# A change to a kernel

A Trainium2 kernel in raw Bass. Each change is traced through the code before it is run; then its result is given, and at the end why.

## The inputs

From the reference program:

~~~python
kernel_name = 'mk_early_fusion_d2_tok_img768_r4_3024fa'
~~~

The reference program's inputs, by name, type and shape:

~~~text
x: float32 [16, 3, 128, 128]
txt: float32 [16, 32, 192]
L0_tok_ln_weight: float32 [3840]
L0_tok_ln_bias: float32 [3840]
L0_tok_proj_weight: float32 [192, 3840]
L0_tok_proj_bias: float32 [192]
L0_attn_W_reduce: float32 [192, 96]
L0_attn_b_reduce: float32 [96]
L0_attn_W_qkv: float32 [96, 288]
L0_attn_b_qkv: float32 [288]
L0_attn_W_proj: float32 [96, 192]
L0_attn_b_proj: float32 [192]
L0_ffn_w_router: float32 [192, 8]
L0_ffn_wi: float32 [8, 192, 768]
L0_ffn_wo: float32 [8, 768, 192]
L1_attn_w_qkv: float32 [576, 192]
L1_attn_w_proj: float32 [192, 192]
L1_attn_b_proj: float32 [192]
L1_ffn_slot_params: float32 [192, 8, 4]
L1_ffn_scale: float32 []
L1_ffn_W_down: float32 [8, 192, 24]
L1_ffn_b_down: float32 [8, 24]
L1_ffn_W_up: float32 [8, 24, 192]
L1_ffn_b_up: float32 [8, 192]
~~~

## The kernel

This version passes the check below. Parts that the changes do not touch are left out, as marked.

~~~python
from contextlib import ExitStack
import concourse.bass as bass
from concourse import mybir
ALU = mybir.AluOpType
ACT = mybir.ActivationFunctionType
F32 = mybir.dt.float32
AX_X = mybir.AxisListType.X
B, C, IMG, PATCH = 16, 3, 128, 16
SIDE = IMG // PATCH
IMG_TOK = SIDE * SIDE
TXT_TOK = 32
N = IMG_TOK + TXT_TOK
D = 192
HD = D // 2
PAIRS = B // 2
PATCH_DIM = PATCH * PATCH * 5 * C
K_IN = C * PATCH * PATCH
K_HALO = C * 4 * PATCH
KT_IN = K_IN // 128
KT = KT_IN + 2
HALO2 = K_HALO - 128
W_TILES = 5 * KT_IN + 1
C1, HEADS0, HDIM0, SEGS = 96, 12, 8, 4
SEG = N // SEGS
GRP = 4
NGRP = HEADS0 // GRP
PADSEG = 32
SCALE0 = float(HDIM0) ** -0.5
E, F = 8, 768
S = 2 * N
CAP = int(2 * 1.25 * S / E)
PADCAP = 64
FT = F // 128
SLOTS = PAIRS * CAP
NS, PS_, HS = 8, 4, 24
NP = NS * PS_
LN_EPS = 1e-5
L1_EPS = 1e-12
L2_EPS = 1e-6
TINY = 1e-18
CONSTS = [("ident", 128), ("ones", 128), ("tri", 96), ("l1mask", 96), ("iota", CAP), ("vmask", 32),
# ... lines 42 to 46 left out
CONST_W = _at
def build(nc, xin, xhalo, txt, wtok, wtok2, lnw, lnb, tokbias, consts, wred, bred, wqkv0, bqkv0, wproj0, bproj0,
          wrouter, wi, wo, wq1, wkv1, wproj1, bproj1, slots, lscale, wdown, bdown, wup, bup, out):
    with ExitStack() as ctx:
        def sb(name, shape, dt=F32):
            return ctx.enter_context(nc.sbuf_tensor("sb_" + name, shape, dt))
        sems = {}
        def sem(name):
            if name not in sems:
                sems[name] = ctx.enter_context(nc.semaphore(name))
            return sems[name]
        PS = ctx.enter_context(nc.psum_tensor("banks", [128, 8, 512], F32))
        cst = sb("cst", [128, CONST_W])
        def const(name, rows=128):
            a, w = CONST_AT[name]
            return cst[0:rows, a:a + w]
# ... lines 63 to 71 left out
        x_k = shared2[:, 0:nx].rearrange("k (q t n) -> k q t n", q=2, t=KT)
        x_sq = shared2[:, nx:2 * nx].rearrange("k (q t n) -> k q t n", q=2, t=KT)
        w_eff = shared2[:, 2 * nx:2 * nx + KT * (D + 1)].rearrange("k (t n) -> k t n", t=KT)
        tok_bias = sb("tok_bias", [128, D])
# ... lines 76 to 87 left out
        mv = sb("mv", [N, 4, 2])
        rs_tmp = sb("rs_tmp", [128, 8, 4])
        rs = sb("rs", [128, 4])
        xn = sb("xn", [N, 4, D])
# ... lines 92 to 116 left out
        comb = shared3[:, 0:4 * E * PADCAP].rearrange("t (q p e c) -> t q p e c", q=2, p=2, e=E)
        xeT = shared2[0:HD].rearrange("k (a e g c) -> k a e g c", a=2, e=E, g=PAIRS)
        wi_sl = sb("wi_sl", [HD, 2, 2, F])
        wo_sl = sb("wo_sl", [128, 2, FT, D])
        hidT = shared4[:].rearrange("f (q t s) -> f q t s", q=2, t=FT)
        e_out = shared[:].rearrange("s (g e) d -> s g e d", g=PAIRS)
        combT = sb("combT", [128, 2, 2, E // 2, N])
        w_q1 = sb("w_q1", [HD, 2, D])
# ... lines 125 to 145 left out
        cmb = sb("cmb", [N, 2, 4, NP])
        c_st = sb("c_st", [N, 3, 4])
        cmbT = sb("cmbT", [128, 4, N])
        dspT = sb("dspT", [128, 2, N])
        d_st = sb("d_st", [128, 3])
        dsp = sb("dsp", [N, 4 * NP])
        x_tT = shared3[:, 0:2 * B * NP].rearrange("k (a s) -> k a s", a=2)
        hidS = shared4[0:HD, 4608:4608 + 2 * B * NP].rearrange("k (a s) -> k a s", a=2)
        y_t = shared2[:, 0:4 * D].rearrange("s (j d) -> s j d", j=4)
        Y_BANK = (4, 5, 6, 0)
        DONE = ((0, 3), (3, 4))
        ident = const("ident")
        ones = const("ones")
        def stand(eng):
            eng.sem_inc(sem("carried_" + ("ve" if eng is nc.vector else "pe")), 1)
        def flip(dst, src):
            rows = src.shape[0]
            return nc.tensor.transpose(dst, src, ident[0:rows, 0:rows])
        block = ctx.enter_context(nc.Block())
        @block.sync
        def _(sp):
            sp.dma_start(cst[:], consts).then_inc(sem("cst_in"), 16)
            sp.dma_start(ln_w[:], lnw).then_inc(sem("lnwb_in"), 16)
            sp.dma_start(ln_b[:], lnb).then_inc(sem("lnwb_in"), 16)
            sp.dma_start(tok_bias[:], tokbias.partition_broadcast(128)).then_inc(sem("tokbias_in"), 16)
            for c in range(3):
                a, b = c * 10, (c + 1) * 10 + (c == 2)
                sp.dma_start(w_tok[:, a:b], wtok[:, a:b]).then_inc(sem(f"wtok_in{c}"), 16)
            sp.dma_start(w_tok2[:], wtok2).then_inc(sem("wtok2_in"), 16)
            sp.dma_start(h[IMG_TOK:N], txt.rearrange("b t d -> t b d")).then_inc(sem("txt_in"), 16)
            for q in range(2):
                sp.dma_start(x_k[:, q, 0:KT - 1], xin[q]).then_inc(sem(f"x_in{q}"), 16)
                sp.dma_start(x_k[0:HALO2, q, KT - 1], xhalo[q]).then_inc(sem(f"x_in{q}"), 16)
            with sp.Fori(1, PAIRS // 2) as i:
                for q in range(2):
                    sp.wait_ge(sem("tok_ps"), i * 2 + (q - 1))
                    sp.dma_start(x_k[:, q, 0:KT - 1], xin[bass.ds(i * 2 + q, 1)]).then_inc(sem(f"x_in{q}"), 16)
                    sp.dma_start(x_k[0:HALO2, q, KT - 1], xhalo[bass.ds(i * 2 + q, 1)]).then_inc(sem(f"x_in{q}"), 16)
            n = 0
            for dst, src in [(w_red[:], wred), (b_red[:], bred), (w_qkv0[:], wqkv0), (b_qkv0[:], bqkv0),
                             (w_proj0[:], wproj0), (b_proj0[:], bproj0.partition_broadcast(N)),
                             (w_router[:], wrouter)]:
                sp.dma_start(dst, src).then_inc(sem("attn0_in"), 16)
            for dst, src in [(w_q1[:], wq1), (w_kv1[:], wkv1), (w_proj1[:], wproj1),
                             (b_proj1[:], bproj1.partition_broadcast(N)), (slot_raw[:], slots),
                             (l_scale[:], lscale.partition_broadcast(HD)), (w_down[:], wdown), (b_down[:], bdown),
                             (w_up[:], wup), (b_up[:], bup)]:
                sp.dma_start(dst, src).then_inc(sem("layer1_in"), 16)
            with sp.Fori(0, E // 2) as i:
                for q in range(2):
                    sp.wait_ge(sem("eo_ps"), i * 4 + 2 * q + 2)
                    sp.dma_start(wi_sl[:, q], wi[bass.ds(i * 2 + q, 1)]).then_inc(sem(f"wexp_in{q}"), 16)
                    sp.dma_start(wo_sl[:, q], wo[bass.ds(i * 2 + q, 1)]).then_inc(sem(f"wexp_in{q}"), 16)
            out_v = out.rearrange("b t d -> t b d")
            for b in range(0, B, 4):
                sp.wait_ge(sem("y_added"), b + 4)
                sp.dma_start(out_v[:, b:b + 4], h[:, b:b + 4]).then_inc(sem("stored"), 16)
            sp.wait_ge(sem("stored"), 16 * (B // 4))
        @block.gpsimd
        def _(gp):
            gp.wait_ge(sem("cst_in"), 16)
            gp.tensor_copy(w_eff[:, :, D], const("mult")).then_inc(sem("mult_ready"), 1)
            gp.memset(qT[:], 0.0).then_inc(sem("pads_zero"), 1)
            gp.memset(h_all[:, 0:4], 0.0).then_inc(sem("pads_zero"), 1)
            gp.memset(h_all[:, B + 4:B + 8], 0.0).then_inc(sem("pads_zero"), 1)
            gp.wait_ge(sem("w_eff"), KT)
            gp.wait_ge(sem("bias_row_ps"), 1)
            gp.memset(shared[:], 0.0).then_inc(sem("pads_zero"), 1)
            gp.wait_ge(sem("attn0_in"), 16 * 7)
            def keep_normalized(i):
                gp.wait_ge(sem("r_xn"), i * 4 + 4)
                gp.tensor_copy(xn2_all[:, bass.ds(i * 4, 4), :], xnr[:]).then_inc(sem("r_kept"), 1)
            with gp.Fori(0, B // 4) as i:
                gp.wait_ge(sem("a_xn"), i * 4 + 4)
                for p in range(4):
                    hp = h_all[:, bass.ds(i * 4 + (4 + p), 1), :]
                    gp.tensor_tensor(hp, hp, b_proj0[:].unsqueeze(1), ALU.add).then_inc(sem("h_biased"), 1)
                keep_normalized(i)
            keep_normalized(B // 4)
            with gp.Fori(0, PAIRS // 2) as i:
                for q in range(2):
                    gp.wait_ge(sem("disp_ps"), i * 4 + 2 * q + 2)
                    if q == 0:
                        gp.wait_ge(sem("r_kept"), B // 4 + 1)
                    gp.tensor_copy(x_disp[:, q], xn2[:, bass.ds(i * 4 + 2 * q, 2), :]).then_inc(sem("xdisp"), 1)
            gp.wait_ge(sem("layer1_in"), 16 * 10)
            gp.wait_ge(sem("xeT"), 2 * PAIRS + 4)
            gp.memset(shared3[:], 0.0).then_inc(sem("pads_zero"), 1)
            with gp.Fori(0, B // 4) as i:
                gp.wait_ge(sem("b_xn"), i * 4 + 4)
                for p in range(4):
                    hp = h[:, bass.ds(i * 4 + p, 1), :]
                    gp.tensor_tensor(hp, hp, b_proj1[:].unsqueeze(1), ALU.add).then_inc(sem("h_biased"), 1)
        @block.tensor
        def _(pe):
            pe.sem_inc(sem("disp_ps"), 4)
            pe.sem_inc(sem("eo_ps"), 4)
            pe.sem_inc(sem("b_h"), 2)
            pe.wait_ge(sem("lnwb_in"), 32)
            for t in range(W_TILES):
                if t % 10 == 0 and t < 30:
                    pe.wait_ge(sem(f"wtok_in{t // 10}"), 16)
                nc.tensor.matmul(PS[:, 0, 0:D], ln_b[:, t:t + 1].to_broadcast([128, 128]), w_tok[:, t],
                                 start=(t == 0), stop=False)
            pe.wait_ge(sem("wtok2_in"), 16)
            nc.tensor.matmul(PS[:, 0, 0:D], ln_b[0:HALO2, W_TILES:W_TILES + 1].to_broadcast([HALO2, 128]), w_tok2[:],
                             start=False, stop=True).then_inc(sem("bias_row_ps"), 1)
            pe.wait_ge(sem("w_eff"), KT)
            for t in range(KT):
                rows = 128 if t < KT - 1 else HALO2
                mm = nc.tensor.matmul(PS[:, 1, 0:D], ones[0:rows], w_eff[0:rows, t, 0:D], start=(t == 0), stop=(t == KT - 1))
            mm.then_inc(sem("col_sum_ps"), 1)
            pe.wait_ge(sem("mult_ready"), 1)
            with pe.Fori(0, PAIRS // 2) as i:
                for q in range(2):
                    pe.wait_ge(sem(f"x_in{q}"), i * 32 + 32)
                    pe.wait_ge(sem("tok_mid"), i * 2 + q + 1)
# ... lines 263 to 271 left out
                    mm.then_inc(sem("tok_ps"), 1)
            pe.wait_ge(sem("attn0_in"), 16 * 7)
            pe.wait_ge(sem("pads_zero"), 4)
            def route_products(i):
# ... lines 276 to 284 left out
                for q in range(2):
                    pe.wait_ge(sem("r_xnT"), i * 2 + q + 1)
                    for p in range(2):
                        for kh in range(2):
                            mm = nc.tensor.matmul(PS[0:N, 4 * q + 3, 4 * N + p * E:4 * N + (p + 1) * E],
                                                  xnT[:, q, kh, p * N:(p + 1) * N], w_router[:, kh],
                                                  start=(kh == 0), stop=(kh == 1))
                    mm.then_inc(sem("r_logit_ps"), 1)
            with pe.Fori(0, B // 4) as i:
                for q in range(2):
                    pe.wait_ge(sem("a_xn"), i * 4 + 2 * q + 2)
                    for p in range(2):
                        for kh in range(2):
                            mm = flip(PS[0:HD, 4 * q, (kh * 2 + p) * N:(kh * 2 + p + 1) * N],
                                      xn[:, 2 * q + p, kh * HD:(kh + 1) * HD])
                    mm.then_inc(sem("a_xnT_ps"), 1)
                for q in range(2):
# ... lines 302 to 377 left out
            with pe.Fori(0, PAIRS // 2) as i:
                for q in range(2):
# ... lines 380 to 382 left out
                    for dh in range(2):
# ... lines 384 to 387 left out
                        mm.then_inc(sem("disp_ps"), 1)
            pe.wait_ge(sem("xeT"), 2 * PAIRS + 4)
            with pe.Fori(0, E // 2) as i:
                for q in range(2):
# ... lines 392 to 413 left out
            def turn_comb(i):
                for q in range(2):
                    for p in range(2):
                        pe.wait_ge(sem("comb"), i * 4 + 2 * q + p + 1)
                        for ep in range(E // 2):
                            mm = flip(PS[:, 4 * q + p, ep * N:(ep + 1) * N],
                                      comb[:, q, p, 2 * ep:2 * ep + 2].rearrange("t e c -> t (e c)"))
                        mm.then_inc(sem("combT_ps"), 1)
            def combine(i):
                for q in range(2):
                    for p in range(2):
                        pe.wait_ge(sem("combT"), i * 4 + 2 * q + p + 1)
                        for ep in range(E // 2):
                            mm = nc.tensor.matmul(PS[0:N, 4 * q + 2, p * D:(p + 1) * D], combT[:, q, p, ep],
                                                  e_out[:, bass.ds(i * 2 + q, 1), ep].rearrange("s g d -> s (g d)"),
                                                  start=(ep == 0), stop=(ep == E // 2 - 1))
                    mm.then_inc(sem("moe_ps"), 1)
# ... lines 431 to 483 left out
            LAST = B // 4 - 1
# ... lines 485 to 537 left out
            def soft_hidden(j):
                pe.wait_ge(sem("s_xtT"), j + 1)
                for mh in range(2):
                    for kh in range(2):
                        mm = nc.tensor.matmul(PS[0:HD, (1, 7)[mh], j * 128:(j + 1) * 128], w_down[:, kh, mh * HD:(mh + 1) * HD],
                                              x_tT[:, kh, j * 128:(j + 1) * 128], start=(kh == 0), stop=(kh == 1))
                mm.then_inc(sem("s_hid_ps"), 1)
            def slot_outputs(j):
                if j >= 2:
                    pe.wait_ge(sem("s_yt"), j - 1)
                for mh in range(2):
                    mm = nc.tensor.matmul(PS[:, 2 + j % 2, 0:D], hidS[:, mh, j * 128:(j + 1) * 128], w_up[:, mh],
                                          start=(mh == 0), stop=(mh == 1))
                mm.then_inc(sem("s_yt_ps"), 1)
            def token_outputs(b):
                j, p = b // 4, b % 4
                pe.wait_ge(sem("s_yt"), j + 1)
                if b >= 4:
                    pe.wait_ge(sem("y_added"), b - 3)
                rows = slice(p * NP, (p + 1) * NP)
                nc.tensor.matmul(PS[0:N, Y_BANK[b % 4], 0:D], cmbT[rows, j], y_t[rows, j], start=True,
                                 stop=True).then_inc(sem("s_y_ps"), 1)
# ... lines 560 to 577 left out
        def _(act):
            def rsqrt_seed(var, tmp, dst, eps, done):
                nc.scalar.activation(tmp, var, ACT.Ln, bias=eps).then_inc(sem("act_ln"), 1)
                act.wait_ge(sem("act_ln"), done)
                return nc.scalar.activation(dst, tmp, ACT.Exp, scale=-0.5)
            act.sem_inc(sem("xeT"), 4)
            act.sem_inc(sem("hidT"), 2)
            eps = eps_col[:, 0:1]
            act.preload_act_table_set("natural_log_exp_and_others")
            act.wait_ge(sem("eps_ready"), 2)
            with act.Fori(0, PAIRS // 2) as i:
                for q in range(2):
                    act.wait_ge(sem(f"x_in{q}"), i * 32 + 32)
                    nc.scalar.activation(x_sq[:, q, 0:KT - 1], x_k[:, q, 0:KT - 1], ACT.Square)
                    nc.scalar.activation(x_sq[0:HALO2, q, KT - 1], x_k[0:HALO2, q, KT - 1], ACT.Square).then_inc(sem("x_sq"), 1)
                    act.wait_ge(sem("tok_var"), i * 2 + q + 1)
                    rsqrt_seed(tok_stat[:, 3:4], tok_stat[:, 4:5], tok_stat[:, 5:6], eps,
                               i * 2 + q + 1).then_inc(sem("tok_seed"), 1)
            LN0 = PAIRS
            act.wait_ge(sem("attn0_in"), 16 * 7)
            act.wait_ge(sem("pads_zero"), 4)
            def norm_seed(i):
                act.wait_ge(sem("a_mv"), i * 4 + 4)
                rsqrt_seed(mv[:, :, 1], rs_tmp[0:N, 0], rs_tmp[0:N, 1], eps[0:N],
                           i * 2 + LN0 + 1).then_inc(sem("a_seed"), 1)
            def route_seed(i):
                act.wait_ge(sem("r_mv"), i * 4 + 4)
                rsqrt_seed(mv[:, :, 1], rs_tmp[0:N, 0], rs_tmp[0:N, 1], eps[0:N],
                           i * 2 + LN0 + 2).then_inc(sem("r_seed"), 1)
            def route_drain(i):
                for q in range(2):
                    act.wait_ge(sem("r_xnT_ps"), i * 2 + q + 1)
                    nc.scalar.copy(xnT[:, q].rearrange("k a t -> k (a t)"), PS[0:HD, 4 * q + 3, 0:4 * N]
                                   ).then_inc(sem("r_xnT"), 1)
                for q in range(2):
                    act.wait_ge(sem("r_logit_ps"), i * 2 + q + 1)
                    nc.scalar.copy(logits_all[:, bass.ds(i * 4 + 2 * q, 2), :],
                                   PS[0:N, 4 * q + 3, 4 * N:4 * N + 2 * E].rearrange("t (p e) -> t p e", p=2)
                                   ).then_inc(sem("r_logit"), 1)
            norm_seed(0)
            with act.Fori(0, B // 4) as i:
                for q in range(2):
                    act.wait_ge(sem("a_xnT_ps"), i * 2 + q + 1)
                    nc.scalar.copy(xnT[:, q].rearrange("k a t -> k (a t)"), PS[0:HD, 4 * q, 0:4 * N]).then_inc(sem("a_xnT"), 1)
                for q in range(2):
                    act.wait_ge(sem("a_xr_ps"), i * 2 + q + 1)
                    nc.scalar.activation(xrT[:, q], PS[0:C1, 4 * q + 1, 0:2 * N], ACT.Identity, bias=b_red[:]
                                         ).then_inc(sem("a_xrT"), 1)
                for q in range(2):
                    nc.scalar.activation(xr_rep[:, q], PS[0:C1, 4 * q + 1, 0:2 * N].rearrange("c (a t) -> c a t", t=SEG)
                                         .unsqueeze(2).to_broadcast([C1, 2 * SEGS, GRP, SEG]), ACT.Identity, bias=b_red[:]
                                         ).then_inc(sem("a_xrT"), 1)
                route_seed(i)
                for q in range(2):
                    act.wait_ge(sem("a_kexp"), i * 2 + q + 1)
                    nc.scalar.activation(qT[:, q, :, :, 0:SEG],
                                         PS[0:C1, 4 * q, 0:2 * N].rearrange("c (p s t) -> c p s t", p=2, s=SEGS),
                                         ACT.Identity, bias=b_qkv0[:, 0:1]).then_inc(sem("a_qT"), 1)
                for q in range(2):
                    act.wait_ge(sem("a_sub"), i * 2 + q + 1)
                    nc.scalar.activation(prob[:, q], prob[:, q], ACT.Exp, scale=SCALE0).then_inc(sem("a_exp"), 1)
                route_drain(i)
                norm_seed(i + 1)
                for q in range(2):
                    for p in range(2):
# ... lines 643 to 645 left out
                for q in range(2):
                    act.wait_ge(sem("a_oT_ps"), i * 2 + q + 1)
                    nc.scalar.activation(oT[:, q], PS[0:C1, 4 * q + 1, 0:2 * N], ACT.Identity, bias=b_qkv0[:, 2:3]
                                         ).then_inc(sem("a_oT"), 1)
            route_seed(B // 4)
# ... lines 651 to 653 left out
            nc.scalar.activation(r_e[:, 1], r_e[:, 0], ACT.Exp).then_inc(sem("r_exp"), 1)
            with act.Fori(0, PAIRS // 2) as i:
                for q in range(2):
                    for dh in range(2):
# ... lines 658 to 661 left out
            act.wait_ge(sem("slot_ss"), 1)
            rsqrt_seed(slot_s[:, 0], slot_s[:, 1], slot_s[:, 2], 0.0, LN1).then_inc(sem("slot_seed"), 1)
            with act.Fori(0, E // 2) as i:
                for q in range(2):
# ... lines 666 to 670 left out
            def drain_comb(i):
                for q in range(2):
                    for p in range(2):
                        act.wait_ge(sem("combT_ps"), i * 4 + 2 * q + p + 1)
                        nc.scalar.copy(combT[:, q, p].rearrange("s e t -> s (e t)"), PS[:, 4 * q + p, 0:E // 2 * N]
                                       ).then_inc(sem("combT"), 1)
            def linear_seed(i):
                act.wait_ge(sem("b_mv"), i * 4 + 4)
                rsqrt_seed(mv[:, :, 1], rs_tmp[0:N, 0], rs_tmp[0:N, 1], eps[0:N], i + LN1 + 1).then_inc(sem("b_seed"), 1)
            def drain_inputs(i):
                for q in range(2):
                    act.wait_ge(sem("b_xnT_ps"), i * 2 + q + 1)
                    nc.scalar.copy(xnT[:, q].rearrange("k a t -> k (a t)"), PS[0:HD, 4 * q + 3, 0:4 * N]
                                   ).then_inc(sem("b_xnT"), 1)
            def drain_keys(i):
                for q in range(2):
                    for p in range(2):
                        act.wait_ge(sem("b_kv"), i * 4 + 2 * q + p + 1)
                        nc.scalar.activation(abs_k[:, q, p], PS[0:N, 4 * q + p, 0:D], ACT.Abs).then_inc(sem("b_absk"), 1)
                    act.wait_ge(sem("b_q_ps"), i * 2 + q + 1)
                    nc.scalar.copy(q1T[:, q].rearrange("k a t -> k (a t)"), PS[0:HD, 4 * q + 2, 0:4 * N]).then_inc(sem("b_q1T"), 1)
            def drain_outputs(i):
                for q in range(2):
                    act.wait_ge(sem("b_oT_ps"), i * 2 + q + 1)
                    nc.scalar.copy(o1T[:, q].rearrange("k p a t -> k (p a t)"), PS[0:HD, 4 * q, 0:4 * N]
                                   ).then_inc(sem("b_o1T"), 1)
            def soft_seed(j):
                act.wait_ge(sem("s_var"), 2 * j + 2)
                rsqrt_seed(soft_st[:, 0:2], soft_st[:, 2:4], soft_st[:, 4:6], 0.0, LN2 + j + 1).then_inc(sem("s_seed"), 1)
            def soft_drain(j):
                act.wait_ge(sem("s_dsp_ps"), j + 1)
                if j > 0:
                    act.wait_ge(sem("s_xt_ps"), j)
                nc.scalar.copy(dsp[:], PS[0:N, 5, 0:128]).then_inc(sem("s_dsp"), 1)
                act.wait_ge(sem("s_cmbT_ps"), j + 1)
                nc.scalar.copy(cmbT[:, j], PS[:, 6, 0:N]).then_inc(sem("s_cmbT"), 1)
            def soft_drain_inputs(j):
                act.wait_ge(sem("s_xt_ps"), j + 1)
                nc.scalar.copy(x_tT[:, :, j * 128:(j + 1) * 128], PS[0:HD, 5, 128:384].rearrange("k (a s) -> k a s", a=2)
                               ).then_inc(sem("s_xtT"), 1)
            LAST = B // 4 - 1
# ... lines 712 to 742 left out
            def soft_gelu(part):
                a, b = DONE[part]
                act.wait_ge(sem("s_hid_ps"), b)
                for mh in range(2):
                    nc.scalar.activation(hidS[:, mh, a * 128:b * 128], PS[0:HD, (1, 7)[mh], a * 128:b * 128], ACT.Gelu,
                                         bias=b_down[:, mh:mh + 1]).then_inc(sem("s_gelu"), 1)
# ... lines 749 to 753 left out
        def _(ve):
            def refine(var, eps, seed, t, dst, base, per, i, k):
                def tick(ins, j):
                    ins.then_inc(sem("dve_newton"), 1)
                    ve.wait_ge(sem("dve_newton"), i * (4 * per) + (base + 4 * k + j))
                tick(ve.scalar_tensor_tensor(t[0], var, eps, seed, ALU.add, ALU.mult), 1)
                tick(ve.tensor_tensor(t[1], t[0], seed, ALU.mult), 2)
                tick(ve.tensor_scalar(t[2], t[1], -0.5, 1.5, ALU.mult, ALU.add), 3)
                tick(ve.tensor_tensor(dst, t[2], seed, ALU.mult), 4)
            ve.sem_inc(sem("e_out"), 4)
            ve.memset(eps_col[:, 0:1], LN_EPS).then_inc(sem("eps_ready"), 1)
            ve.memset(eps_col[:, 1:2], 0.0).then_inc(sem("eps_ready"), 1)
            ve.wait_ge(sem("lnwb_in"), 32)
            ve.wait_ge(sem("wtok_in0"), 16)
            n = 0
            for t in range(KT - 1):
                shifts = range(5 * t, 5 * t + 5) if t < KT_IN else range(5 * t, 5 * t + 1)
                for k in shifts:
                    if k in (10, 20):
                        ve.wait_ge(sem(f"wtok_in{k // 10}"), 16)
                    dst = w_eff[:, t, 0:D]
                    if k == shifts[0]:
                        ins = ve.tensor_scalar(dst, w_tok[:, k], ln_w[:, k:k + 1], None, ALU.mult)
                    else:
                        ve.wait_ge(sem("fold"), n)
                        ins = ve.scalar_tensor_tensor(dst, w_tok[:, k], ln_w[:, k:k + 1], dst, ALU.mult, ALU.add)
                    if k == shifts[-1]:
                        ins.then_inc(sem("w_eff"), 1)
                    else:
                        ins.then_inc(sem("fold"), 1)
                        n += 1
            ve.wait_ge(sem("wtok2_in"), 16)
            ve.tensor_scalar(w_eff[0:HALO2, KT - 1, 0:D], w_tok2[:], ln_w[0:HALO2, W_TILES:W_TILES + 1], None,
                             ALU.mult).then_inc(sem("w_eff"), 1)
            ve.wait_ge(sem("bias_row_ps"), 1)
            ve.wait_ge(sem("tokbias_in"), 16)
            ve.tensor_tensor(bias_row[:], PS[:, 0, 0:D], tok_bias[:], ALU.add).then_inc(sem("bias_row"), 1)
            ve.wait_ge(sem("col_sum_ps"), 1)
            ve.tensor_copy(col_sum[:], PS[:, 1, 0:D]).then_inc(sem("bias_row"), 1)
            ve.wait_ge(sem("bias_row"), 2)
            ve.sem_inc(sem("tok_mid"), 2)
            st = tok_stat
            with ve.Fori(0, PAIRS // 2) as i:
                for q in range(2):
                    ps = PS[:, 2 + q]
                    ve.wait_ge(sem("tok_ps"), i * 2 + q + 1)
                    ve.tensor_scalar(st[:, 0:1], ps[:, D:D + 1], -1.0 / PATCH_DIM, None, ALU.mult).then_inc(sem("tok_m"), 1)
                    ve.tensor_scalar(st[:, 1:2], ps[:, 200:201], 1.0 / PATCH_DIM, None, ALU.mult).then_inc(sem("tok_m"), 1)
                    ve.wait_ge(sem("tok_m"), i * 6 + q * 3 + 2)
                    ve.tensor_tensor(st[:, 2:3], st[:, 0:1], st[:, 0:1], ALU.mult).then_inc(sem("tok_m"), 1)
                    ve.wait_ge(sem("tok_m"), i * 6 + q * 3 + 3)
                    ve.tensor_tensor(st[:, 3:4], st[:, 1:2], st[:, 2:3], ALU.subtract).then_inc(sem("tok_var"), 1)
                    ve.scalar_tensor_tensor(tok_mid[:], col_sum[:], st[:, 0:1], ps[:, 0:D], ALU.mult, ALU.add
                                            ).then_inc(sem("tok_mid"), 1)
                    ve.wait_ge(sem("tok_seed"), i * 2 + q + 1)
                    refine(st[:, 3:4], LN_EPS, st[:, 5:6], [st[:, 6:7], st[:, 7:8], st[:, 8:9]], st[:, 9:10], 0, 2, i, q)
                    ve.wait_ge(sem("tok_mid"), i * 2 + q + 3)
                    for p in range(2):
                        rows = slice(p * IMG_TOK, (p + 1) * IMG_TOK)
                        ve.scalar_tensor_tensor(h[0:IMG_TOK, bass.ds(i * 4 + 2 * q + p, 1), :].rearrange("t b d -> t (b d)"),
                                                tok_mid[rows], st[rows, 9:10], bias_row[rows], ALU.mult, ALU.add
                                                ).then_inc(sem("h_tok"), 1)
            NW0 = 4 * PAIRS
            def moments(i, np_, name, base, per, at=4):
                stand(ve)
                for p in range(np_):
                    ve.bn_stats(stat6[:, p], h_all[:, bass.ds(i * np_ + (at + p), 1), :].rearrange("t b d -> t (b d)")
                                ).then_inc(sem("stat6"), 1)
                for p in range(np_):
                    ve.wait_ge(sem("stat6"), i * per + (base + p + 1))
                    stand(ve)
                    ve.bn_aggr(mv[:, p], stat6[:, p]).then_inc(sem(name + "_mv"), 1)
            def normalize(i, np_, name, dst, scale, at=4):
                for p in range(np_):
                    ve.tensor_scalar(dst[:, p], h_all[:, bass.ds(i * np_ + (at + p), 1), :].rearrange("t b d -> t (b d)"),
                                     mv[:, p, 0:1], scale[0:N, p:p + 1], ALU.subtract, ALU.mult).then_inc(sem(name), 1)
            tmp4 = [rs_tmp[0:N, 2], rs_tmp[0:N, 3], rs_tmp[0:N, 4]]
            ve.wait_ge(sem("txt_in"), 16)
            ve.wait_ge(sem("h_tok"), B)
            ve.wait_ge(sem("attn0_in"), 16 * 7)
            hm = const("headmask", C1).unsqueeze(2).to_broadcast([C1, GRP, 2 * N])
            vm = const("vmask", GRP * SEG)
            every_key = [128, NGRP, 2 * GRP, SEG]
            def norm_rest(i):
                ve.wait_ge(sem("a_seed"), i + 1)
                refine(mv[:, :, 1], LN_EPS, rs_tmp[0:N, 1], tmp4, rs[0:N], NW0, 2, i, 0)
                normalize(i, 4, "a_xn", xn, rs)
            def route_moments(i):
                moments(i, 4, "r", 4, 8, at=0)
            def route_norm(i):
                ve.wait_ge(sem("r_seed"), i + 1)
                refine(mv[:, :, 1], LN_EPS, rs_tmp[0:N, 1], tmp4, rs[0:N], NW0, 2, i, 1)
                normalize(i, 4, "r_xn", xnr, rs, at=0)
            ve.wait_ge(sem("pads_zero"), 4)
            moments(0, 4, "a", 0, 8)
            norm_rest(0)
            with ve.Fori(0, B // 4) as i:
                route_moments(i)
                for q in range(2):
                    ve.wait_ge(sem("a_qk_ps"), i * 2 + q + 1)
                    ve.scalar_tensor_tensor(k_exp[:, q], PS[0:C1, 4 * q, 2 * N:4 * N].unsqueeze(1).to_broadcast([C1, GRP, 2 * N]),
                                            b_qkv0[:, 1:2], hm, ALU.add, ALU.mult).then_inc(sem("a_kexp"), 1)
                route_norm(i)
                for q in range(2):
                    for p in range(2):
# ... lines 859 to 863 left out
                for q in range(2):
# ... lines 865 to 869 left out
                    ve.tensor_tensor(pr, s_ps, smax[:, q].unsqueeze(3).to_broadcast(every_key), ALU.subtract
                                     ).then_inc(sem("a_sub"), 1)
                moments(i + 1, 4, "a", 0, 8)
                for q in range(2):
                    pr = prob[:, q].rearrange("q g p (h k) -> q g (p h) k", k=SEG)
# ... lines 875 to 881 left out
                ve.wait_ge(sem("a_xnT_ps"), i * 2 + 2)
                norm_rest(i + 1)
                for q in range(2):
                    ve.wait_ge(sem("a_proj_ps"), i * 2 + q + 1)
# ... lines 886 to 895 left out
            def wide(x):
                return x.unsqueeze(2).to_broadcast([N, B, E])
            step = [0]
            def then(ins):
                step[0] += 1
                ins.then_inc(sem("r_step"), 1)
                ve.wait_ge(sem("r_step"), step[0])
            rev = const("rev", N).unsqueeze(1).to_broadcast([N, B, E])
            ve.wait_ge(sem("r_logit"), PAIRS + 2)
            then(ve.tensor_reduce(r_top[:, 0], logits[:], AX_X, ALU.max))
            ve.tensor_tensor(r_e[:, 0], logits[:], wide(r_top[:, 0]), ALU.subtract).then_inc(sem("r_shift"), 1)
            def pick(src, best, tmp, dst):
                then(ve.tensor_tensor(tmp, src, wide(best), ALU.is_equal))
                then(ve.tensor_tensor(tmp, tmp, rev, ALU.mult))
                then(ve.tensor_reduce(r_top[:, 1], tmp, AX_X, ALU.max))
                return ve.tensor_tensor(dst, tmp, wide(r_top[:, 1]), ALU.is_equal)
# ... lines 912 to 930 left out
            def place(b):
                return slot_of[:, bass.ds(b, 1), :].rearrange("t b e -> t (b e)").unsqueeze(2).to_broadcast([N, E, CAP])
# ... lines 933 to 961 left out
            def build_comb(i):
                for q in range(2):
                    for p in range(2):
                        cm = comb[:, q, p, :, 0:CAP]
                        b = i * 4 + (2 * q + p)
                        ve.tensor_tensor(cm, iota, place(b), ALU.is_equal).then_inc(sem("comb_hot"), 1)
                        ve.wait_ge(sem("comb_hot"), i * 4 + 2 * q + p + 1)
                        g = gate_of[:, bass.ds(b, 1), :].rearrange("t b e -> t (b e)").unsqueeze(2).to_broadcast([N, E, CAP])
                        ve.tensor_tensor(cm, cm, g, ALU.mult).then_inc(sem("comb"), 1)
# ... lines 971 to 984 left out
            def add_combined(i):
                for q in range(2):
                    ve.wait_ge(sem("moe_ps"), i * 2 + q + 1)
                    hp = h[:, bass.ds(i * 4 + 2 * q, 2), :]
                    ve.tensor_tensor(hp, hp, PS[0:N, 4 * q + 2, 0:2 * D].rearrange("t (p d) -> t p d", p=2), ALU.add
                                     ).then_inc(sem("moe_h"), 1)
                ve.wait_ge(sem("moe_h"), i * 2 + 2)
                moments(i, 4, "b", 2 * B + 8, 4)
                ve.wait_ge(sem("b_seed"), i + 1)
                refine(mv[:, :, 1], LN_EPS, rs_tmp[0:N, 1], tmp4, rs[0:N], NW1, 1, i, 0)
                normalize(i, 4, "b_xn", xn, rs)
# ... lines 996 to 1023 left out
            def add_projected(i):
                for q in range(2):
                    ve.wait_ge(sem("b_proj_ps"), i * 2 + q + 1)
                    ve.wait_ge(sem("h_biased"), i * 4 + (B + 4))
                    hp = h[:, bass.ds(i * 4 + 2 * q, 2), :]
                    ve.tensor_tensor(hp, hp, PS[0:N, 4 * q + 1, 0:2 * D].rearrange("t (p d) -> t p d", p=2), ALU.add
                                     ).then_inc(sem("b_h"), 1)
            def soft_rows(j):
                ve.wait_ge(sem("b_h"), 2 * j + 4)
                moments(j, 4, "s", 3 * B + 8, 4)
                ve.wait_ge(sem("s_mv"), j * 4 + 4)
                ve.tensor_scalar(soft_st[:, 0], mv[:, :, 1], LN_EPS, None, ALU.add).then_inc(sem("s_var"), 1)
                ve.tensor_scalar(soft_st[:, 1], mv[:, :, 1], TINY, None, ALU.max).then_inc(sem("s_var"), 1)
                ve.wait_ge(sem("s_var"), 2 * j + 2)
                ve.wait_ge(sem("s_seed"), j + 1)
                refine(soft_st[:, 0:2], 0.0, soft_st[:, 4:6],
                       [soft_st[:, 6:8], soft_st[:, 8:10], soft_st[:, 10:12]], soft_st[:, 2:4], NW2, 1, j, 0)
                def tick(ins, k):
                    ins.then_inc(sem("s_scale"), 1)
                    ve.wait_ge(sem("s_scale"), j * 5 + k)
# ... lines 1044 to 1071 left out
            LAST = B // 4 - 1
# ... lines 1073 to 1089 left out
            def keep_own(part):
                a, b = DONE[part]
                for mh in range(2):
                    ve.wait_ge(sem("s_gelu"), 2 * part + mh + 1)
                    hv = hidS[:, mh, a * 128:b * 128].rearrange("k (b n s) -> k b n s", n=NS, s=PS_)
                    own = upm[:, mh * NS:(mh + 1) * NS].unsqueeze(1).unsqueeze(3).to_broadcast([HD, (b - a) * 4, NS, PS_])
                    ve.tensor_tensor(hv, hv, own, ALU.mult).then_inc(sem("s_hidm"), 1)
            def add_up_bias(j):
                ve.wait_ge(sem("s_yt_ps"), j + 1)
                ve.tensor_tensor(y_t[:, j], PS[:, 2 + j % 2, 0:D], b_up[:], ALU.add).then_inc(sem("s_yt"), 1)
            def add_soft(b):
                ve.wait_ge(sem("s_y_ps"), b + 1)
                ve.tensor_tensor(h[:, b], h[:, b], PS[0:N, Y_BANK[b % 4], 0:D], ALU.add).then_inc(sem("y_added"), 1)
# ... lines 1103 to 1111 left out
def constants():
# ... lines 1113 to 1119 left out
    c["iota"] = np.tile(np.arange(CAP), (128, 1))
    c["vmask"] = (r[:GRP * SEG, None] // SEG == r[None, :32] // HDIM0)
    c["upmask"] = np.concatenate([(r[:HD, None] // HS + mh * 4 == r[None, :NS]) for mh in range(2)], axis=1)
    c["rev"] = np.tile(E - np.arange(E), (128, 1))
# ... lines 1124 to 1126 left out
    m[:KT_IN] = np.tile((1 + inner[:, None] + inner[None, :]).reshape(-1), C).reshape(KT_IN, 128)
# ... lines 1128 to 1135 left out
def halo(t):
    import numpy as np
    return np.concatenate([t[..., 1:-1, 0], t[..., 1:-1, -1], t[..., 0, 1:-1], t[..., -1, 1:-1]], axis=-1)
def kernel(**inputs):
# ... lines 1140 to 1143 left out
    P = PATCH
# ... lines 1145 to 1151 left out
    xin = allk[:(KT - 1) * 128].reshape(KT - 1, 128, PAIRS, 128).transpose(2, 1, 0, 3)
    xhalo = allk[(KT - 1) * 128:].reshape(HALO2, PAIRS, 128).transpose(1, 0, 2)
    def fold(t):
        t = t.reshape(-1, P, P, 5, C).transpose(3, 4, 1, 2, 0)
        win = np.zeros((5, C, P + 2, P + 2, t.shape[-1]), np.float32)
        for s, (dy, dx) in enumerate([(0, 0), (0, -1), (0, 1), (-1, 0), (1, 0)]):
            win[s, :, 1 + dy:1 + dy + P, 1 + dx:1 + dx + P] = t[s]
        inn = win[:, :, 1:-1, 1:-1].reshape(5, KT_IN, 128, -1).transpose(2, 1, 0, 3).reshape(128, 5 * KT_IN, -1)
        ring = [win[1][:, 1:-1, 0], win[2][:, 1:-1, -1], win[3][:, 0, 1:-1], win[4][:, -1, 1:-1]]
        ring = np.stack(ring, 1).reshape(K_HALO, -1)
        return np.concatenate([inn, ring[:128, None]], 1), ring[128:]
    wtok, wtok2 = fold(v["L0_tok_proj_weight"])
    def columns(t):
        a, b = fold(t[None])
        out = np.zeros((128, W_TILES + 1), np.float32)
        out[:, :W_TILES] = a[..., 0]
        out[:HALO2, W_TILES] = b[:, 0]
        return out
    def halves(w):
        return w.reshape(2, HD, -1).transpose(1, 0, 2)
    wqkv1 = v["L1_attn_w_qkv"].T
    arrays = {
# ... lines 1174 to 1187 left out
        "bup": np.tile(np.repeat(v["L1_ffn_b_up"], PS_, axis=0), (4, 1)),
# ... lines 1189 to 1191 left out
    for name, a in arrays.items():
        a = np.ascontiguousarray(a)
        feeds[f"in_{name}"] = a
        args[name] = nc.dram_tensor(f"in_{name}", a.shape, F32, kind="ExternalInput").ap()
    args["out"] = nc.dram_tensor("out_0", (B, N, D), F32, kind="ExternalOutput").ap()
# ... lines 1197 to 1200 left out
~~~

## The check

Each version is built for the chip and then run in the instruction-level simulator with its race detector on. The run must end, and the outputs must be finite and agree with the reference within bounds. A version can fail by a data race, a semaphore race, a deadlock, NaN or inf, wrong values, a read of memory that it has not written, or a refusal by the build. The simulator fills memory that was never written with NaN and refuses most reads of bytes that still belong to an earlier tile.

## Change 1, to the kernel above

~~~diff
--- before.py
+++ after.py
@@ -152,6 +152,7 @@
         x_tT = shared3[:, 0:2 * B * NP].rearrange("k (a s) -> k a s", a=2)
         hidS = shared4[0:HD, 4608:4608 + 2 * B * NP].rearrange("k (a s) -> k a s", a=2)
         y_t = shared2[:, 0:4 * D].rearrange("s (j d) -> s j d", j=4)
+        W_CHUNKS = (0, 5, 15, 25, W_TILES)
         Y_BANK = (4, 5, 6, 0)
         DONE = ((0, 3), (3, 4))
         ident = const("ident")
@@ -164,28 +165,26 @@
         block = ctx.enter_context(nc.Block())
         @block.sync
         def _(sp):
-            sp.dma_start(cst[:], consts).then_inc(sem("cst_in"), 16)
             sp.dma_start(ln_w[:], lnw).then_inc(sem("lnwb_in"), 16)
             sp.dma_start(ln_b[:], lnb).then_inc(sem("lnwb_in"), 16)
-            sp.dma_start(tok_bias[:], tokbias.partition_broadcast(128)).then_inc(sem("tokbias_in"), 16)
-            for c in range(3):
-                a, b = c * 10, (c + 1) * 10 + (c == 2)
+            for c, (a, b) in enumerate(zip(W_CHUNKS, W_CHUNKS[1:])):
                 sp.dma_start(w_tok[:, a:b], wtok[:, a:b]).then_inc(sem(f"wtok_in{c}"), 16)
             sp.dma_start(w_tok2[:], wtok2).then_inc(sem("wtok2_in"), 16)
+            sp.dma_start(cst[:], consts).then_inc(sem("cst_in"), 16)
+            sp.dma_start(tok_bias[:], tokbias.partition_broadcast(128)).then_inc(sem("tokbias_in"), 16)
             sp.dma_start(h[IMG_TOK:N], txt.rearrange("b t d -> t b d")).then_inc(sem("txt_in"), 16)
             for q in range(2):
                 sp.dma_start(x_k[:, q, 0:KT - 1], xin[q]).then_inc(sem(f"x_in{q}"), 16)
                 sp.dma_start(x_k[0:HALO2, q, KT - 1], xhalo[q]).then_inc(sem(f"x_in{q}"), 16)
-            with sp.Fori(1, PAIRS // 2) as i:
-                for q in range(2):
-                    sp.wait_ge(sem("tok_ps"), i * 2 + (q - 1))
-                    sp.dma_start(x_k[:, q, 0:KT - 1], xin[bass.ds(i * 2 + q, 1)]).then_inc(sem(f"x_in{q}"), 16)
-                    sp.dma_start(x_k[0:HALO2, q, KT - 1], xhalo[bass.ds(i * 2 + q, 1)]).then_inc(sem(f"x_in{q}"), 16)
-            n = 0
             for dst, src in [(w_red[:], wred), (b_red[:], bred), (w_qkv0[:], wqkv0), (b_qkv0[:], bqkv0),
                              (w_proj0[:], wproj0), (b_proj0[:], bproj0.partition_broadcast(N)),
                              (w_router[:], wrouter)]:
                 sp.dma_start(dst, src).then_inc(sem("attn0_in"), 16)
+            with sp.Fori(1, PAIRS // 2) as i:
+                for q in range(2):
+                    sp.wait_ge(sem("tok_ps"), i * 2 + (q - 1))
+                    sp.dma_start(x_k[:, q, 0:KT - 1], xin[bass.ds(i * 2 + q, 1)]).then_inc(sem(f"x_in{q}"), 16)
+                    sp.dma_start(x_k[0:HALO2, q, KT - 1], xhalo[bass.ds(i * 2 + q, 1)]).then_inc(sem(f"x_in{q}"), 16)
             for dst, src in [(w_q1[:], wq1), (w_kv1[:], wkv1), (w_proj1[:], wproj1),
                              (b_proj1[:], bproj1.partition_broadcast(N)), (slot_raw[:], slots),
                              (l_scale[:], lscale.partition_broadcast(HD)), (w_down[:], wdown), (b_down[:], bdown),
@@ -243,8 +242,8 @@
             pe.sem_inc(sem("b_h"), 2)
             pe.wait_ge(sem("lnwb_in"), 32)
             for t in range(W_TILES):
-                if t % 10 == 0 and t < 30:
-                    pe.wait_ge(sem(f"wtok_in{t // 10}"), 16)
+                if t in W_CHUNKS:
+                    pe.wait_ge(sem(f"wtok_in{W_CHUNKS.index(t)}"), 16)
                 nc.tensor.matmul(PS[:, 0, 0:D], ln_b[:, t:t + 1].to_broadcast([128, 128]), w_tok[:, t],
                                  start=(t == 0), stop=False)
             pe.wait_ge(sem("wtok2_in"), 16)
@@ -585,14 +584,19 @@
             eps = eps_col[:, 0:1]
             act.preload_act_table_set("natural_log_exp_and_others")
             act.wait_ge(sem("eps_ready"), 2)
-            with act.Fori(0, PAIRS // 2) as i:
+            def square_and_seed(i, ahead):
                 for q in range(2):
                     act.wait_ge(sem(f"x_in{q}"), i * 32 + 32)
                     nc.scalar.activation(x_sq[:, q, 0:KT - 1], x_k[:, q, 0:KT - 1], ACT.Square)
                     nc.scalar.activation(x_sq[0:HALO2, q, KT - 1], x_k[0:HALO2, q, KT - 1], ACT.Square).then_inc(sem("x_sq"), 1)
                     act.wait_ge(sem("tok_var"), i * 2 + q + 1)
                     rsqrt_seed(tok_stat[:, 3:4], tok_stat[:, 4:5], tok_stat[:, 5:6], eps,
-                               i * 2 + q + 1).then_inc(sem("tok_seed"), 1)
+                               i * 2 + (q + 1 + ahead)).then_inc(sem("tok_seed"), 1)
+            with act.Fori(0, PAIRS // 2 - 1) as i:
+                square_and_seed(i, 0)
+            act.wait_ge(sem("a_mv"), 4)
+            rsqrt_seed(mv[:, :, 1], rs_tmp[0:N, 0], rs_tmp[0:N, 1], eps[0:N], PAIRS - 1).then_inc(sem("a_seed"), 1)
+            square_and_seed(PAIRS // 2 - 1, 1)
             LN0 = PAIRS
             act.wait_ge(sem("attn0_in"), 16 * 7)
             act.wait_ge(sem("pads_zero"), 4)
@@ -614,7 +618,6 @@
                     nc.scalar.copy(logits_all[:, bass.ds(i * 4 + 2 * q, 2), :],
                                    PS[0:N, 4 * q + 3, 4 * N:4 * N + 2 * E].rearrange("t (p e) -> t p e", p=2)
                                    ).then_inc(sem("r_logit"), 1)
-            norm_seed(0)
             with act.Fori(0, B // 4) as i:
                 for q in range(2):
                     act.wait_ge(sem("a_xnT_ps"), i * 2 + q + 1)
@@ -769,8 +772,8 @@
             for t in range(KT - 1):
                 shifts = range(5 * t, 5 * t + 5) if t < KT_IN else range(5 * t, 5 * t + 1)
                 for k in shifts:
-                    if k in (10, 20):
-                        ve.wait_ge(sem(f"wtok_in{k // 10}"), 16)
+                    if k > 0 and k in W_CHUNKS:
+                        ve.wait_ge(sem(f"wtok_in{W_CHUNKS.index(k)}"), 16)
                     dst = w_eff[:, t, 0:D]
                     if k == shifts[0]:
                         ins = ve.tensor_scalar(dst, w_tok[:, k], ln_w[:, k:k + 1], None, ALU.mult)
@@ -793,7 +796,7 @@
             ve.wait_ge(sem("bias_row"), 2)
             ve.sem_inc(sem("tok_mid"), 2)
             st = tok_stat
-            with ve.Fori(0, PAIRS // 2) as i:
+            def tokens(i, done):
                 for q in range(2):
                     ps = PS[:, 2 + q]
                     ve.wait_ge(sem("tok_ps"), i * 2 + q + 1)
@@ -806,14 +809,13 @@
                     ve.scalar_tensor_tensor(tok_mid[:], col_sum[:], st[:, 0:1], ps[:, 0:D], ALU.mult, ALU.add
                                             ).then_inc(sem("tok_mid"), 1)
                     ve.wait_ge(sem("tok_seed"), i * 2 + q + 1)
-                    refine(st[:, 3:4], LN_EPS, st[:, 5:6], [st[:, 6:7], st[:, 7:8], st[:, 8:9]], st[:, 9:10], 0, 2, i, q)
+                    refine(st[:, 3:4], LN_EPS, st[:, 5:6], [st[:, 6:7], st[:, 7:8], st[:, 8:9]], st[:, 9:10], done, 2, i, q)
                     ve.wait_ge(sem("tok_mid"), i * 2 + q + 3)
                     for p in range(2):
                         rows = slice(p * IMG_TOK, (p + 1) * IMG_TOK)
                         ve.scalar_tensor_tensor(h[0:IMG_TOK, bass.ds(i * 4 + 2 * q + p, 1), :].rearrange("t b d -> t (b d)"),
                                                 tok_mid[rows], st[rows, 9:10], bias_row[rows], ALU.mult, ALU.add
                                                 ).then_inc(sem("h_tok"), 1)
-            NW0 = 4 * PAIRS
             def moments(i, np_, name, base, per, at=4):
                 stand(ve)
                 for p in range(np_):
@@ -828,7 +830,16 @@
                     ve.tensor_scalar(dst[:, p], h_all[:, bass.ds(i * np_ + (at + p), 1), :].rearrange("t b d -> t (b d)"),
                                      mv[:, p, 0:1], scale[0:N, p:p + 1], ALU.subtract, ALU.mult).then_inc(sem(name), 1)
             tmp4 = [rs_tmp[0:N, 2], rs_tmp[0:N, 3], rs_tmp[0:N, 4]]
+            with ve.Fori(0, PAIRS // 2 - 1) as i:
+                tokens(i, 0)
             ve.wait_ge(sem("txt_in"), 16)
+            ve.wait_ge(sem("h_tok"), 4)
+            moments(0, 4, "a", 0, 8)
+            ve.wait_ge(sem("a_seed"), 1)
+            refine(mv[:, :, 1], LN_EPS, rs_tmp[0:N, 1], tmp4, rs[0:N], 4 * (PAIRS - 2), 0, 0, 0)
+            normalize(0, 4, "a_xn", xn, rs)
+            tokens(PAIRS // 2 - 1, 4)
+            NW0 = 4 * PAIRS
             ve.wait_ge(sem("h_tok"), B)
             ve.wait_ge(sem("attn0_in"), 16 * 7)
             hm = const("headmask", C1).unsqueeze(2).to_broadcast([C1, GRP, 2 * N])
@@ -845,8 +856,6 @@
                 refine(mv[:, :, 1], LN_EPS, rs_tmp[0:N, 1], tmp4, rs[0:N], NW0, 2, i, 1)
                 normalize(i, 4, "r_xn", xnr, rs, at=0)
             ve.wait_ge(sem("pads_zero"), 4)
-            moments(0, 4, "a", 0, 8)
-            norm_rest(0)
             with ve.Fori(0, B // 4) as i:
                 route_moments(i)
                 for q in range(2):
~~~

### Trace

1. Hunks in order.
   - `W_CHUNKS = (0, 5, 15, 25, W_TILES)`: new names for the `w_tok` pieces.
   - SP: `cst` and `tok_bias` loads move behind `w_tok2`; `w_tok` goes in four pieces (`wtok_in0..3`); the `attn0_in` loads move before the `x_k` loop; `n = 0` goes.
   - PE: waits on `wtok_in{...}` follow `W_CHUNKS`.
   - ACT: the token loop runs three trips, then a seed on `mv`/`rs_tmp`, then the fourth trip with `ahead = 1`; `norm_seed(0)` goes (`act_ln`, `a_seed`, `tok_seed`).
   - DVE: chunk waits; `tokens(i, done)`; `moments(0)`, a `refine` and `normalize` before the fourth token trip; the old `moments(0)` and `norm_rest(0)` go (`stat6`, `mv`, `rs`, `xn`, `dve_newton`, `a_xn`).

2. Sizes: KT_IN = 768/128 = 6, KT = 8, K_HALO = 192, HALO2 = 64, W_TILES = 31, PAIRS = 8, N = 96.

3. Chunk waits. The pairs are (0,5), (5,15), (15,25), (25,31), on sems 0 to 3. PE waits at t = 0, 5, 15, 25. DVE takes chunk 0 from the older `ve.wait_ge(sem("wtok_in0"), 16)` and meets k = 5, 15, 25 in its shifts (k runs 0..29, then 30). Every tile is covered by a wait before its read, and each semaphore belongs to one DMA of 16.

4. `act_ln` counts. Trips 0..2 give 1..6. The inserted seed waits for `PAIRS - 1` = 7. The fourth trip waits for 6 + (q + 2) = 8 and 9. The first `route_seed(0)` waits for 0 + 8 + 2 = 10, `norm_seed(1)` for 2 + 8 + 1 = 11. The sequence is unbroken.

5. `dve_newton` counts. Trips 0..2 reach 24. The inserted `refine` has per = 0 and base 4 * 6 = 24, so 25..28. `tokens(3, 4)` waits for 3*8 + 4 + 4q + j = 29..36. `route_norm(0)` waits for 32 + 4 + j = 37..40, and `norm_rest(1)` for 8 + 32 + j = 41..44. `stat6` is still 1..4 before `route_moments` takes 5..8. All agree.

6. Can the early normalisation read `h` too soon? `moments(0, 4, "a", 0, 8)` reads `h_all` 4..7, which are batches 0..3. Image rows come from trip 0, covered by `h_tok >= 4` (12 increments are issued by then, and DVE is a strict FIFO). Text rows are covered by `txt_in`, which now stands in front. The `pads_zero` memsets touch `h_all` 0..3 and 20..23, `qT`, `shared` and `shared3`, not these slices. `mv`, `rs_tmp`, `rs` and `xn` are printed as tensors of their own; the allocation of `stat6` is left out.

7. Does the earlier `a_xn` let another engine in too soon? Pool waits `a_xn >= 4`, then adds `b_proj0` to `h_all` 4..7. Those reads by `normalize` are done when the count arrives, and the last token trip writes batches 12..15, other bytes. Pool waited on `attn0_in` at 112 for `b_proj0`. PE reaches `xn` only after its token loop. No overlap is met.

8. Could ACT and DVE block each other? DVE finishes trip 2 with `tok_seed` 6, issues four `bn_aggr`, and waits `a_seed >= 1`. ACT, after its third trip, waits `a_mv >= 4` and then seeds. Neither needs PE's fourth trip. PE's fourth trip needs `x_sq`, which ACT gives once past the seed. SP's loop waits on `tok_ps` 2..7, reached by trips 0..3. The cycle does not exist. `x_sq` reuse in trip 3 still follows `tok_var` of trip 2.

9. Moved `attn0_in` loads: SP no longer holds them behind `tok_ps`. Their readers all wait for 112. Whether any destination shares bytes with `w_tok` is decided on allocation lines left out, so no finding rests on it.

10. Moved `cst` load: who reads `cst` before waiting for it? Pool waits `cst_in >= 16` before `const("mult")`. PE's first reader is
    `mm = nc.tensor.matmul(PS[:, 1, 0:D], ones[0:rows], w_eff[0:rows, t, 0:D], ...)`,
    where `ones = const("ones")` is a slice of `cst`. The waits before it on PE are `lnwb_in` 32, `wtok_in0..3` 16, `wtok2_in` 16 and `w_eff` 8. `mult_ready`, the only one carrying `cst_in`, is waited for after this loop.

11. Does `w_eff >= KT` carry `cst_in` through another engine? Its eight increments are all DVE's: seven last shifts and the `w_tok2` scaling. DVE waits before them on `lnwb_in`, `wtok_in*`, `fold` and `wtok2_in`. Pool's write into column D increments `mult_ready`, not `w_eff`. Nothing there names `cst_in`.

12. What stood for it before? `cst` was the first DMA on SP, ahead of every one PE waits for. The Trainium skill's DMA page says completion is not FIFO per issuing engine, so that was order on a queue only; yet the passing version got through, which suggests that queue position counts in the check. After the change `cst` is issued after `w_tok2`, so every DMA that PE and DVE have waited for stands ahead of it. Even granting queue order, none of them implies that `cst` has landed.

13. Could timing hide it? DVE runs 31 dependent steps on `w_tok` and `w_tok2` before `w_eff` reaches 8, while `cst` follows directly behind `w_tok2`. Most folds run while later chunks arrive, so the data may have landed when `ones` is read, giving finite values. The accesses stay unordered: a DMA write of `cst` and a PE read of the same columns. If the read came first it would meet NaN, but the race detector concerns the missing order itself.

14. Among the later readers of `cst`: PE's `ident` follows `mult_ready`; DVE's `headmask` and `vmask` come behind `a_*` counts that PE raises after `mult_ready`. Those hold. `tok_bias` is read after `tokbias_in`.

15. Weighing: counters, early normalisation and chunking close. The one open place is PE reading `ones` for the column sum with no path from `cst_in`, on every schedule. The forecast is a data race on `cst`; an unwritten read is the less likely form.

Verdict before the run: it fails with a data race (chance of passing: 14 in 100).

### Result

The version failed with a data race.

~~~text
RaceCondition: Single-core race (core 0)
READ(sb_cst) without proper synchronization with prior op WRITE(sb_cst) that updates cst_in to 16, but this READ only waited on cst_in >= 0. The prior op is SDMA packets on HWDGE queue of SP (qSPDynamicHW) engines 0,1,2,3,4,5,6,7,8,9,10,11,12,13,14,15 (#7 on engine 0).
Prior Instruction I-59 :  SP DMACopy out=[dt.float32@sb_cst_set:[[576, 128], [1, 576]]] in=[dt.float32@in_consts_set:[[576, 128], [1, 576]]] queue=qSPDynamicHW mode=Copy oob_is_err=True cce_op=AluOpType.bypass single_packet=False ant_dge_precooked=True  update:S[cst_in]+=16
Current Instruction I-360 :  PE Matmult wait:S[w_eff]>=8 out=[dt.float32@banks_set+512:[[4096, 128], [1, 192]]] in=[dt.float32@sb_tok_xeT_set+4096:[[7680, 128], [1, 192]], dt.float32@sb_cst_set+128:[[576, 128], [1, 128]]] start_tensor_calc=True stop_tensor_calc=False tile_size=(128, 128) tile_position=(0, 0) 
~~~

## Trying a fix

Steps 10 to 12 found this fault: the message's I-360 is PE's column-sum matmul reading `ones` from `sb_cst` after `w_eff` >= 8 alone, while I-59, the `cst` load, raises `cst_in` to 16. PE needs its own `cst_in` wait before that loop; the load may keep its later place on SP.

~~~diff
--- before.py
+++ after.py
@@ -251,4 +251,5 @@
                              start=False, stop=True).then_inc(sem("bias_row_ps"), 1)
             pe.wait_ge(sem("w_eff"), KT)
+            pe.wait_ge(sem("cst_in"), 16)
             for t in range(KT):
                 rows = 128 if t < KT - 1 else HALO2
~~~

Only the `cst` load raises `cst_in`, so 16 means the whole tensor has landed before PE reads `ones`. The load waits for nothing on SP, so the new wait cannot close a cycle, and no count moves. The risk is a second fault behind the first: the early normalisation, the seed between token trips, or the `attn0_in` loads, whose destinations may share bytes on left-out lines. The printed counts agree, so a pass is likelier. Chance of passing: 77 in 100.

The patched version passed the check.

The pass confirms that the missing `cst_in` order was the only fault this check finds; the patched version was not run on a chip. The patch cures the fault and gives up no part of the change: the bias-row matmuls stay free of the `cst` load. In "after `w_eff` >= 8 alone", "alone" fits only the wait shown in the message; PE had also waited on `lnwb_in`, `wtok_in0` to `wtok_in3` and `wtok2_in`.

## Why change 1 failed

Rule, from the Trainium skill's DMA page: the data of a load on SP's queue is proved landed only by the full count of the DMA that writes it, or of one issued behind it on the same queue and on all its engines, since a semaphore increment lands after every earlier write of its SDMA engine. Before the change `ln_w`, with 128 partitions, likely ran on all 16, so `lnwb_in` 32 covered `cst`.

A chip would be exposed too: nothing orders the read after the write. Whether timing hides it is not run.

The trace in hindsight. The forecast was right. Steps 10 and 11 decided it.

- Step 8, "SP's loop waits on `tok_ps` 2..7, reached by trips 0..3": `i * 2 + (q - 1)` for i = 1 to 3 gives 1 to 6, reached by trips 0 to 2.
- Step 10, "`mult_ready`, the only one carrying `cst_in`": PE's later `pads_zero` 4 carries it too, also after the loop.
- Step 12, "order on a queue only": the strongly ordered increments made it completion order for 16-engine loads.
- Step 13, "31 dependent steps on `w_tok` and `w_tok2`": 31 on `w_tok` plus one on `w_tok2` is 32, of which 24 wait on `fold`.

Steps 6, 9 and 14 lean partly on left-out lines. The failing run settles that no other wait stood in for `cst_in`; in the patched version, which keeps the early normalisation and the moved `attn0_in` loads, the check found no fault in them.

To carry over. When a load is moved later on a DMA queue, list each first reader of its buffer and check that it waits, directly or through another engine, on that load's full count or on that of a load still issued behind it on all its engines. A reader without such a wait may have been covered only by loads issued behind it.
